# A change to a kernel

A Trainium2 kernel in raw Bass. Each change is traced through the code before it is run; then its result is given, and at the end why.

## The inputs

From the reference program:

~~~python
kernel_name = 'mk_macaron_d1_jaxref_r8_d13f30'
~~~

The reference program's inputs, by name, type and shape:

~~~text
L0_attn_inputs: float32 [4, 256, 512]
L0_attn_conv_w: float32 [3, 512, 384]
L0_attn_conv_b: float32 [384]
L0_attn_wq: float32 [128, 16, 64]
L0_attn_bq: float32 [16, 64]
L0_attn_wk: float32 [128, 16, 64]
L0_attn_bk: float32 [16, 64]
L0_attn_wv: float32 [128, 16, 64]
L0_attn_bv: float32 [16, 64]
L0_attn_wo: float32 [16, 64, 128]
L0_attn_bo: float32 [128]
L0_attn_proj_w: float32 [128, 512]
L0_attn_proj_b: float32 [512]
L0_ffn_w1: float32 [1792, 512]
L0_ffn_mean_w1: float32 [1792, 512]
L0_ffn_w2: float32 [512, 1792]
L0_ffn_mean_w2: float32 [512, 1792]
L0_ffn_w3: float32 [1792, 512]
L0_ffn_mean_w3: float32 [1792, 512]
~~~

## The kernel

This version passes the check below. Parts that the changes do not touch are left out, as marked.

~~~python
from contextlib import ExitStack
import concourse.bass as bass
from concourse import mybir
F32 = mybir.dt.float32
F32R = mybir.dt.float32r
I32 = mybir.dt.int32
I8 = mybir.dt.int8
ALU = mybir.AluOpType
ACT = mybir.ActivationFunctionType
AX_X = mybir.AxisListType.X
P = 128
BANK = 512
TOK = 1024
DM = 512
INTER = 1792
SEQS = 4
SEQ = TOK // SEQS
HALF = 512
KT = DM // P
NT = INTER // P
HT = HALF // P
W = 128
HEADS = 16
DH = 64
HD = HEADS * DH
BLK = 128
TAPS = 3
NEG = -1e30
EPS = 1e-5
RSQRT_MAGIC = float(0x5F3759DF)
RING = 4
CH1 = NT // 2
DIFF_DVE = (5, 6)
PREFETCH = 4
SCALE = DH ** -0.5
CONV_OUT = 3 * W
AW = TAPS * KT * CONV_OUT // BANK + 2 * HD // BANK
ST = SEQ // P
MT = HD // P
GH = 8
UNITS = ST * HEADS // GH
B_CONV, B_Q, B_K, B_V, B_O = 0, 3, 3 + MT, 3 + 2 * MT, 3 + 3 * MT
F_X, F_C, F_Q, F_K, F_V, FRONT = 0, 2, 5, 9, 13, 14
def at_least(eng, sem, value):
    if not (isinstance(value, int) and value <= 0):
        eng.wait_ge(sem, value)
def macaron(nc, x_in, w_in, base_in, attw_in, bias_in, projb_in, scratch, out):
    with ExitStack() as ctx:
        def at(name, shape, offset, dt=F32):
            return nc.alloc_sbuf_tensor_at(name, [P] + shape, dt, offset=offset)
        def sem(name):
            return ctx.enter_context(nc.semaphore(name))
        COMMON = 640
        x = at("x", [TOK // P, DM], COMMON)
        o = COMMON + 4 * TOK // P * DM
        ident = at("ident", [P], o)
        ones = at("ones", [P], o + 512)
        stats = at("stats", [HT, 6], o + 1024)
        newton = at("newton", [HT], o + 1120)
        varep = at("varep", [HT], o + 1152)
        mv = at("mv", [2 * HT, 2], o + 1184)
        rstd = at("rstd", [2 * HT], o + 1504)
        abs_sum = at("abs_sum", [3, NT], o + 1248)
        abs_tot = at("abs_tot", [3], o + 1440)
        coeff = at("coeff", [3], o + 1472)
        ident_r = at("ident_r", [P], o + 1536, F32R)
        mask_r = at("mask_r", [4, BLK], o + 2048, F32R)
        projb = at("projb", [DM], o + 4096)
        bias = at("bias", [B_O + 1], o + 6144)
        o = COMMON + 22656
        w13_h = at("w13_h", [2, 2, 512], o, F32R)
        w13_l = at("w13_l", [2, 2, 512], o + 8192, F32R)
        w2_h = at("w2_h", [2, DM], o + 16384, F32R)
        w2_l = at("w2_l", [2, DM], o + 20480, F32R)
        hid = at("hid", [2, HALF], o + 24576)
        hid_h = at("hid_h", [2, HALF], o + 28672, F32R)
        hid_l = at("hid_l", [2, HALF], o + 32768, F32R)
        xT_h = at("xT_h", [KT, HALF], o + 36864, F32R)
        xT_l = at("xT_l", [KT, HALF], o + 45056, F32R)
        WTS = o + 53248
        wts = at("wts", [3, NT, 512], WTS)
        R3 = WTS + 4 * NT * 3 * 512
        sgn = at("sgn", [3, NT, 512], R3, I8)
        gates = at("gates", [NT, HALF], R3 + 21504)
        raw = at("raw", [RING, 1024], R3 + 50176)
        xn = [at("xn_a", [HT, DM], R3 + 21504), at("xn_b", [HT, DM], R3 + 57344)]
        mask_f = at("mask_f", [4, BLK], R3 + 21504 + 4 * 512 * (NT - 1))
        aw_h = at("aw_h", [AW, BANK], R3, F32R)
        aw_l = at("aw_l", [AW, BANK], R3 + 26624, F32R)
        aw_raw = at("aw_raw", [2, BANK], R3 + 53248)
        a = COMMON + 22656
        probs = at("probs", [2, GH * BLK], a)
        pT_h = at("pT_h", [2, 4 * BLK], a + 8192, F32R)
        pT_l = at("pT_l", [2, 4 * BLK], a + 12288, F32R)
        pw_h = at("pw_h", [DM], a + 16384, F32R)
        pw_l = at("pw_l", [DM], a + 18432, F32R)
        qT_h = at("qT_h", [MT, SEQ], a + 20480, F32R)
        qT_l = at("qT_l", [MT, SEQ], a + 28672, F32R)
        kT_h = at("kT_h", [MT, SEQ], a + 36864, F32R)
        kT_l = at("kT_l", [MT, SEQ], a + 45056, F32R)
        a, b, c = (WTS + (m * NT + PREFETCH) * 2048 for m in range(3))
        xp_h = at("xp_h", [KT, SEQ + 2], a, F32R)
        xp_l = at("xp_l", [KT, SEQ + 2], a + 4128, F32R)
        mraw = [at("mraw_0", [2, BANK], R3 + 61440), at("mraw_1", [2, BANK], a + 8256)]
        cT_h = at("cT_h", [2, SEQ], a + 12352, F32R)
        cT_l = at("cT_l", [2, SEQ], a + 14400, F32R)
        cv = at("cv", [SEQ], a + 16448)
        vt_h = at("vt_h", [ST, W], a + 17472, F32R)
        vt_l = at("vt_l", [ST, W], a + 18496, F32R)
        m_h = at("m_h", [HEADS, W], b, F32R)
        m_l = at("m_l", [HEADS, W], b + 8192, F32R)
        yT_h = at("yT_h", [SEQ], b + 16384, F32R)
        yT_l = at("yT_l", [SEQ], b + 17408, F32R)
        row_max = at("row_max", [2, GH], b + 18432)
        neg_max = at("neg_max", [2, GH], b + 18496)
        row_sum = at("row_sum", [2, GH], b + 18560)
        inv_sum = at("inv_sum", [2, GH], b + 18624)
        out_bias = at("out_bias", [1], b + 18688)
        zT_h = at("zT_h", [2, 4, ST, BLK], c, F32R)
        zT_l = at("zT_l", [2, 4, ST, BLK], c + 8192, F32R)
        xs = at("xs", [ST, DM], R3 + 57344)
        def columns(part, first, n):
            return part[:, :, :].rearrange("p c n -> p (c n)")[:, first:first + n]
        def conv_w(part, tap, k, m):
            return columns(part, (tap * KT + k) * CONV_OUT + m * W, W)
        K_COL = TAPS * KT * CONV_OUT
        Q_COL = K_COL + HD
        bank = [ctx.enter_context(nc.psum_tensor(f"bank{i}", [P, BANK], F32)) for i in range(8)]
        ps_gate, ps_up, acc = bank[0:2], bank[2:4], bank[4:8]
        ps_xT = bank[0:4]
        ps_total = bank[4]
        ps_front, ps_y, ps_turn, ps_score = bank[0:3], bank[3], bank[4:6], bank[6:8]
        ps_m = [bank[2], bank[3], bank[2], bank[3]]
        x_loaded = [sem("x_loaded_a"), sem("x_loaded_b")]
        raw_loaded = [sem(f"raw_loaded{i}") for i in range(RING)]
        diff_done = sem("diff_done")
        dve_diff = sem("dve_diff")
        sign_done = sem("sign_done")
        abs_done = sem("abs_done")
        tot_ready = sem("tot_ready")
        tot_sum = sem("tot_sum")
        const_ready = sem("const_ready")
        dve_chain = sem("dve_chain")
        xn_ready = sem("xn_ready")
        xT_done = sem("xT_done")
        xT_hi = sem("xT_hi")
        xT_lo = sem("xT_lo")
        w1_formed = sem("w1_formed")
        w3_formed = sem("w3_formed")
# ... lines 150 to 181 left out
        front_done = sem("front_done")
        front_hi = sem("front_hi")
        front_lo = sem("front_lo")
        score_done = sem("score_done")
        max_found = sem("max_found")
# ... lines 187 to 201 left out
        def chunk_slot(k):
            return k % RING, k // RING + 1
        def pool_diffs(k):
            return k + 1 - sum(1 for c in DIFF_DVE if c < k)
        def ring_steps(eng, body):
            for t in range(4):
                body(t, t, 0)
            with eng.Fori(0, (NT - 6) // 4) as j:
                for q in range(4):
                    body(j * 4 + (4 + q), 4 + q, j)
            for t in range(NT - 2, NT):
                body(t, t, 0)
        def tile_of(m, i):
            return wts[:, m, bass.ds(i, 1), :].rearrange("p a n -> p (a n)")
        def small_chunk(m, tt, j):
            k = CH1 + (m - 1) * NT + tt
            return k % RING, j + (k // RING + 1)
        def before(m):
            return CH1 + (m - 1) * NT
        def split_of(f):
            return f + 1 if f < F_C + 2 else f
# ... lines 223 to 225 left out
            def load_chunk1(k):
                at_least(sp, abs_done, k - RING + 1)
                at_least(sp, sign_done, k - RING + 1)
                slot, _ = chunk_slot(k)
                sp.dma_start(raw[:, slot, :], w_in[:, 1024 * k:1024 * (k + 1)]).then_inc(raw_loaded[slot], 16)
                sp.dma_start(wts[:, 0, 2 * k:2 * k + 2, :].rearrange("p t n -> p (t n)"),
                             base_in[:, 1024 * k:1024 * (k + 1)]).then_inc(raw_loaded[slot], 16)
            def load_small_chunk(m, t, tt, j):
                if m == 1:
                    at_least(sp, abs_done, t + (before(m) - RING + 1))
                at_least(sp, sign_done, t + (before(m) - RING + 1))
                slot, _ = small_chunk(m, tt, j)
                cols = bass.ds(t * 512 + m * NT * 512, 512)
                sp.dma_start(raw[:, slot, 0:512], w_in[:, cols]).then_inc(raw_loaded[slot], 16)
                sp.dma_start(tile_of(m, t), base_in[:, cols]).then_inc(raw_loaded[slot], 16)
            def load_attw_chunk(c, slot):
                at_least(sp, aw_hi, c - 1)
                at_least(sp, aw_lo, c - 1)
                sp.dma_start(aw_raw[:, slot, :], attw_in[:, bass.ds(c * BANK, BANK)]).then_inc(aw_loaded[slot], 16)
            def load_attw(c0, c1, first):
                if first:
                    sp.wait_ge(sign_done, before(3))
                for c in range(c0, c0 + 2):
                    load_attw_chunk(c, c % 2)
                with sp.Fori(1, (c1 - c0) // 2) as j:
                    for q in range(2):
                        load_attw_chunk(j * 2 + (c0 + q), (c0 + q) % 2)
                if (c1 - c0) % 2:
                    load_attw_chunk(c1 - 1, (c1 - 1) % 2)
            def load_formed(i, slot, j):
                at_least(sp, w_loaded[slot], j * 16)
                sp.dma_start(wts[:, :, bass.ds(i, 1), :].rearrange("p a b n -> p a (b n)"),
                             scratch[:, bass.ds(i * 1536, 1536)].rearrange("p (a n) -> p a n", a=3)
                             ).then_inc(w_loaded[slot], 16)
# ... lines 260 to 291 left out
        def _(pool):
# ... lines 293 to 307 left out
            def small_diff(m, t, tt, j):
                slot, use = small_chunk(m, tt, j)
                pool.wait_ge(raw_loaded[slot], use * 32)
                pool.tensor_tensor(raw[:, slot, 0:512], raw[:, slot, 0:512], tile_of(m, t),
                                   ALU.subtract).then_inc(diff_done, 1)
            for m in (1, 2):
                ring_steps(pool, lambda t, tt, j: small_diff(m, t, tt, j))
            pool.wait_ge(small_loaded, 32)
            with pool.Fori(0, SEQS) as s:
                pool.wait_ge(xs_ready, s + 1)
                for t in range(ST):
# ... lines 319 to 321 left out
        def _(act):
            def sign1(k):
                if k in DIFF_DVE:
                    act.wait_ge(dve_diff, DIFF_DVE.index(k) + 1)
                else:
                    act.wait_ge(diff_done, pool_diffs(k))
                slot, _ = chunk_slot(k)
                act.activation(sgn[:, 0, 2 * k:2 * k + 2, :],
                               raw[:, slot, :].rearrange("p (t n) -> p t n", t=2), ACT.Sign).then_inc(sign_done, 1)
            def small_sign(m, t, tt, j):
                act.wait_ge(diff_done, t + (before(m) - len(DIFF_DVE) + 1))
                r = raw[:, small_chunk(m, tt, j)[0], 0:512]
                ins = act.activation(sgn[:, m, bass.ds(t, 1), :].rearrange("p a n -> p (a n)"), r, ACT.Sign)
                if m == 2:
                    ins = act.activation(r, r, ACT.Abs, accum_out=abs_sum[:, 2, bass.ds(t, 1)])
                ins.then_inc(sign_done, 1)
            def xT_high(p, first=0, last=KT):
                for k in range(first, last):
                    act.wait_ge(xT_done, KT * p + k + 1)
                    act.activation(xT_h[:, k, :], ps_xT[k][:, :], ACT.Copy).then_inc(xT_hi, 1)
            def early_high(m, t, tt):
                n = m * NT + tt
                act.wait_ge((w1_formed, w3_formed)[m], t + 1)
                at_least(act, early_done, t + (m * NT - 3))
                act.activation(w13_h[:, n % 2, n // 2 % 2, :], tile_of(m, t), ACT.Copy).then_inc(w13_hi, 1)
            def silu_store(t, tt):
                act.wait_ge(early_done, t + 1)
                act.activation(gates[:, bass.ds(t, 1), :].rearrange("p a n -> p (a n)"), bank[tt % 4][:, :],
                               ACT.Silu).then_inc(silu_done, 1)
            def w13_high(i, base, b):
                at_least(act, up_done, i + (base - NT - 1))
                act.activation(w13_h[:, b, :, :], wts[:, 0:2, bass.ds(i, 1), :].rearrange("p a b n -> p a (b n)"),
                               ACT.Copy).then_inc(w13_hi, 1)
            def w2_high(i, base, b, first):
                if first:
                    act.wait_ge(w2_formed, i + 1)
                at_least(act, down_done, i + (base - 1))
                act.activation(w2_h[:, b, :], tile_of(2, i), ACT.Copy).then_inc(w2_hi, 1)
            def hid_high(i, base, b, first):
                act.wait_ge(hid_ready, i + (base + 1))
                at_least(act, down_done, i + (base - 1))
                src = gates[:, bass.ds(i, 1), :].rearrange("p a n -> p (a n)") if first else hid[:, b, :]
                act.activation(hid_h[:, b, :], src, ACT.Copy).then_inc(hid_hi, 1)
            def silu(i, base, b):
                act.wait_ge(gate_done, i + (base - NT + 1))
                at_least(act, hid_lo, i + (base - 1))
                act.activation(hid[:, b, :], ps_gate[b][:, :], ACT.Silu).then_inc(silu_done, 1)
            def attw_high(c, slot, use):
                act.wait_ge(aw_loaded[slot], use * 16)
                act.activation(aw_h[:, bass.ds(c, 1), :].rearrange("p a n -> p (a n)"), aw_raw[:, slot, :],
                               ACT.Copy).then_inc(aw_hi, 1)
# ... lines 373 to 394 left out
            def next_half(p):
                w2_high(0, NT * p, 0, False)
                xT_high(p)
                w13_high(1, NT * p, 1)
# ... lines 399 to 406 left out
            def gate_step(t, tt, j):
                early_high(0, t, tt)
                small_sign(1, t, tt, j)
                if tt >= 2:
                    silu_store(t - 2, tt - 2)
            def up_step(t, tt, j):
                early_high(1, t, tt)
                if isinstance(t, int) and t < 2:
                    silu_store(NT - 2 + t, NT - 2 + t)
                small_sign(2, t, tt, j)
            ring_steps(act, gate_step)
            ring_steps(act, up_step)
            def down_step(i, b):
                hid_high(i, 0, b, True)
                w2_high(i, 0, b, True)
# ... lines 422 to 431 left out
            def high(out, in_, bias_column=None):
                if bias_column is None:
                    return act.activation(out, in_, ACT.Copy)
                return act.activation(out, in_, ACT.Identity, bias=bias_column)
            def front(n, f):
                act.wait_ge(front_done, n * FRONT + (f + 1))
                src = ps_front[f % 3]
                if f < F_C:
                    ins = high(xp_h[:, 2 * f:2 * f + 2, 1:SEQ + 1], src[:, :].rearrange("p (k n) -> p k n", k=2))
                elif f < F_Q:
                    m = f - F_C
                    ins = high(cT_h[:, m, :], src[:, 0:SEQ], bias[:, B_CONV + m:B_CONV + m + 1])
                elif f < F_V:
                    part, col = (qT_h, B_Q) if f < F_K else (kT_h, B_K)
                    for e in range(2):
                        m = (f - F_Q) % 4 * 2 + e
                        ins = high(part[:, m, :], src[:, e * SEQ:(e + 1) * SEQ], bias[:, col + m:col + m + 1])
                else:
                    ins = high(vt_h[:, :, :].rearrange("p b n -> p (b n)"), src[:, 0:SEQ])
                ins.then_inc(front_hi, 1)
# ... lines 452 to 461 left out
            def probs_high(s, u):
                for e in range(2):
                    act.wait_ge(turn_done, s * 2 * UNITS + (2 * u + e + 1))
                    high(pT_h[:, e, :], ps_turn[e][:, :]).then_inc(turn_hi, 1)
            def z_high(s, u):
                for e in range(2):
                    act.wait_ge(z_done, s * 2 * UNITS + (2 * u + e + 1))
                    high(zT_h[:, e, :, u % ST, :], ps_turn[e][:, :].rearrange("p (k n) -> p k n", k=4)).then_inc(z_hi, 1)
            def y_high(s):
                act.wait_ge(y_done, s + 1)
                high(yT_h[:, :], ps_y[:, 0:SEQ], out_bias[:, :]).then_inc(y_hi, 1)
            def attend(s, n, after):
                def fronts(first, last):
                    if n is not None:
                        for f in range(first, last):
                            front(n, f)
# ... lines 478 to 496 left out
                z_high(s, 3)
                fronts(F_K + 3, F_V)
                y_high(s)
                fronts(F_V, FRONT)
                if after is not None:
                    for f in range(F_X, F_C):
                        front(after, f)
            act.wait_ge(w_saved, 16 * NT)
            act.wait_ge(w2_lo, 2 * NT)
            act.wait_ge(small_loaded, 32)
            for f in range(F_X, F_C):
                front(0, f)
            for q in range(4):
                act.wait_ge(m_done, q + 1)
                high(m_h[:, 4 * q:4 * q + 4, :].rearrange("p a n -> p (a n)"), ps_m[q][:, :]).then_inc(m_hi, 1)
            act.wait_ge(down_done, 2 * NT)
            act.wait_ge(aw_loaded[AW % 2], 16 * (AW // 2 + 1))
            high(pw_h[:, :], aw_raw[:, AW % 2, :]).then_inc(aw_hi, 1)
            for f in range(F_C, FRONT):
                if f != F_C + 2:
                    front(0, f)
            for f in range(F_X, F_C):
                front(1, f)
            act.wait_ge(bias_ready, 1)
            with act.Fori(0, SEQS - 2) as s:
                attend(s, s + 1, s + 2)
            attend(SEQS - 2, SEQS - 1, None)
            attend(SEQS - 1, None, None)
            act.wait_ge(w_loaded[0], 16)
            w13_high(0, 2 * NT, 0)
            xT_high(2, KT - 1)
            act.wait_ge(x_attended, 2 * HT)
            w2_high(0, 2 * NT, 0, False)
            act.wait_ge(w_loaded[1], 16)
            w13_high(1, 2 * NT, 1)
            passes(2, True)
            passes(3, False)
        @block.vector
        def _(dve):
            chain = [0]
            def link(ins):
                chain[0] += 1
                ins.then_inc(dve_chain, 1)
                dve.wait_ge(dve_chain, chain[0])
            def norm_sums(p):
                for t in range(HT):
                    last = dve.bn_stats(stats[:, t, :], x[:, HT * p + t, :])
                link(last)
            def norm_stats(p):
                half = slice(HT * p, HT * (p + 1))
                v, r, w = varep[:, :], rstd[:, half], newton[:, :]
                dve.memset(v, EPS)
                for t in range(HT):
                    last = dve.bn_aggr(mv[:, HT * p + t, :], stats[:, t, :])
                link(last)
                link(dve.tensor_tensor(v, mv[:, half, 1], v, ALU.add))
                link(dve.tensor_scalar(r.bitcast(I32), v.bitcast(I32), -0.5, RSQRT_MAGIC, ALU.mult, ALU.add))
                for _ in range(3):
                    link(dve.scalar_tensor_tensor(out=w, in0=r, scalar=-0.5, in1=r, op0=ALU.mult, op1=ALU.mult))
                    link(dve.tensor_tensor(w, w, v, ALU.mult))
                    link(dve.scalar_tensor_tensor(out=r, in0=w, scalar=1.5, in1=r, op0=ALU.add, op1=ALU.mult))
            def normalise(p, first=0, last=HT):
                for t in range(first, last):
                    i = HT * p + t
                    ins = dve.tensor_scalar(xn[p][:, t, :], x[:, i, :], mv[:, i, 0:1], rstd[:, i:i + 1],
                                            ALU.subtract, ALU.mult)
                if last == HT:
                    ins.then_inc(xn_ready, 1)
            def xT_low(p, first=0, last=KT):
                for k in range(first, last):
                    dve.wait_ge(xT_hi, KT * p + k + 1)
                    dve.tensor_tensor(xT_l[:, k, :], ps_xT[k][:, :], xT_h[:, k, :].bitcast(F32),
                                      ALU.subtract).then_inc(xT_lo, 1)
            def sum_abs1(k):
                slot, use = chunk_slot(k)
                if k in DIFF_DVE:
                    dve.wait_ge(raw_loaded[slot], 32 * use)
                    r = raw[:, slot, :].rearrange("p (t n) -> p t n", t=2)
                    dve.tensor_tensor(r, r, wts[:, 0, 2 * k:2 * k + 2, :], ALU.subtract).then_inc(dve_diff, 1)
                    dve.wait_ge(dve_diff, DIFF_DVE.index(k) + 1)
                else:
                    dve.wait_ge(diff_done, pool_diffs(k))
                dve.tensor_reduce(abs_sum[:, 0, k:k + 1], raw[:, slot, :], AX_X, ALU.add,
                                  apply_absolute_value=True).then_inc(abs_done, 1)
            def small_sum(t, tt, j):
                dve.wait_ge(diff_done, t + (before(1) - len(DIFF_DVE) + 1))
                dve.tensor_reduce(abs_sum[:, 1, bass.ds(t, 1)], raw[:, small_chunk(1, tt, j)[0], 0:512],
                                  AX_X, ALU.add, apply_absolute_value=True).then_inc(abs_done, 1)
            def form(m, i, done):
                dve.scalar_tensor_tensor(out=tile_of(m, i), in0=sgn[:, m, bass.ds(i, 1), :].rearrange("p a n -> p (a n)"),
                                         scalar=coeff[:, m:m + 1], in1=tile_of(m, i), op0=ALU.mult,
                                         op1=ALU.add).then_inc(done, 1)
            def early_low(m, t, tt):
                n = m * NT + tt
                dve.wait_ge(w13_hi, t + (m * NT + 1))
                at_least(dve, early_done, t + (m * NT - 3))
                dve.tensor_tensor(w13_l[:, n % 2, n // 2 % 2, :], tile_of(m, t),
                                  w13_h[:, n % 2, n // 2 % 2, :].bitcast(F32), ALU.subtract).then_inc(w13_lo, 1)
            def w13_low(i, base, b):
                dve.wait_ge(w13_hi, i + (base + NT + 1))
                dve.tensor_tensor(w13_l[:, b, :, :], wts[:, 0:2, bass.ds(i, 1), :].rearrange("p a b n -> p a (b n)"),
                                  w13_h[:, b, :, :].bitcast(F32), ALU.subtract).then_inc(w13_lo, 1)
            def w2_low(i, base, b):
                dve.wait_ge(w2_hi, i + (base + 1))
                dve.tensor_tensor(w2_l[:, b, :], tile_of(2, i),
                                  w2_h[:, b, :].bitcast(F32), ALU.subtract).then_inc(w2_lo, 1)
            def hidden_early(t, tt):
                dve.wait_ge(silu_done, t + 1)
                dve.wait_ge(early_done, t + (NT + 1))
                h = gates[:, bass.ds(t, 1), :].rearrange("p a n -> p (a n)")
                dve.tensor_tensor(h, h, bank[(NT + tt) % 4][:, :], ALU.mult).then_inc(hid_ready, 1)
            def hidden_early_low(i, b):
                dve.wait_ge(hid_hi, i + 1)
                dve.tensor_tensor(hid_l[:, b, :], gates[:, bass.ds(i, 1), :].rearrange("p a n -> p (a n)"),
                                  hid_h[:, b, :].bitcast(F32), ALU.subtract).then_inc(hid_lo, 1)
            def hidden(i, base, b):
                dve.wait_ge(silu_done, i + (base + 1))
                dve.wait_ge(up_done, i + (base - NT + 1))
                h = hid[:, b, :]
                dve.tensor_tensor(h, h, ps_up[b][:, :], ALU.mult).then_inc(hid_ready, 1)
                dve.wait_ge(hid_hi, i + (base + 1))
                dve.tensor_tensor(hid_l[:, b, :], h, hid_h[:, b, :].bitcast(F32), ALU.subtract).then_inc(hid_lo, 1)
            def attw_low(c, slot):
                dve.wait_ge(aw_hi, c + 1)
                high, low = (v[:, bass.ds(c, 1), :].rearrange("p a n -> p (a n)") for v in (aw_h, aw_l))
                dve.tensor_tensor(low, aw_raw[:, slot, :], high.bitcast(F32), ALU.subtract).then_inc(aw_lo, 1)
            def low(out, in_, high, bias_column=None):
                if bias_column is None:
                    return dve.tensor_tensor(out, in_, high.bitcast(F32), ALU.subtract)
                return dve.scalar_tensor_tensor(out=out, in0=in_, scalar=bias_column, in1=high.bitcast(F32),
                                                op0=ALU.add, op1=ALU.subtract)
            def sequence_norm(n):
                for t in range(ST):
                    i = bass.ds(n * ST + t, 1)
                    ins = dve.tensor_scalar(xs[:, t, :], x[:, i, :].rearrange("p a n -> p (a n)"),
                                            mv[:, i, 0:1].rearrange("p a n -> p (a n)"), rstd[:, i],
                                            ALU.subtract, ALU.mult)
                ins.then_inc(xs_ready, 1)
            def front(n, f):
                if f == F_C + 2:
                    dve.wait_ge(front_done, n * FRONT + (f + 1))
                else:
                    dve.wait_ge(front_hi, n * (FRONT - 1) + split_of(f))
                src = ps_front[f % 3]
                if f < F_C:
                    ins = low(xp_l[:, 2 * f:2 * f + 2, 1:SEQ + 1], src[:, :].rearrange("p (k n) -> p k n", k=2),
                              xp_h[:, 2 * f:2 * f + 2, 1:SEQ + 1])
                elif f < F_C + 2:
                    m = f - F_C
                    ins = low(cT_l[:, m, :], src[:, 0:SEQ], cT_h[:, m, :], bias[:, B_CONV + m:B_CONV + m + 1])
                elif f == F_C + 2:
                    ins = dve.tensor_scalar(cv[:, :], src[:, 0:SEQ], bias[:, B_CONV + 2:B_CONV + 3], None, ALU.add)
                elif f < F_V:
                    hi, lo, col = (qT_h, qT_l, B_Q) if f < F_K else (kT_h, kT_l, B_K)
                    for e in range(2):
                        m = (f - F_Q) % 4 * 2 + e
                        ins = low(lo[:, m, :], src[:, e * SEQ:(e + 1) * SEQ], hi[:, m, :], bias[:, col + m:col + m + 1])
                else:
                    ins = low(vt_l[:, :, :].rearrange("p b n -> p (b n)"), src[:, 0:SEQ],
                              vt_h[:, :, :].rearrange("p b n -> p (b n)"))
                ins.then_inc(front_lo, 1)
            def maxima(s, u):
                for e in range(2):
                    dve.wait_ge(score_done, s * 2 * UNITS + (2 * u + e + 1))
                    ins = dve.tensor_reduce(row_max[:, u % 2, 4 * e:4 * e + 4],
                                            ps_score[e][:, :].rearrange("p (k n) -> p k n", k=4), AX_X, ALU.max)
                ins.then_inc(max_found, 1)
                dve.wait_ge(max_found, s * UNITS + (u + 1))
                dve.tensor_scalar(neg_max[:, u % 2, :], row_max[:, u % 2, :], -SCALE, None,
                                  ALU.mult).then_inc(max_ready, 1)
            def probabilities(s, u):
                dve.wait_ge(exp_done, s * 2 * UNITS + (2 * u + 2))
                dve.reciprocal(inv_sum[:, u % 2, :], row_sum[:, u % 2, :]).then_inc(sum_inverted, 1)
                dve.wait_ge(sum_inverted, s * UNITS + (u + 1))
                p = probs[:, u % 2, :].rearrange("p (h n) -> p h n", h=GH)
                dve.tensor_tensor(p, p, inv_sum[:, u % 2, :].unsqueeze(2).broadcast_to([P, GH, BLK]),
                                  ALU.mult).then_inc(norm_done, 1)
            def probs_low(s, u):
                for e in range(2):
                    dve.wait_ge(turn_hi, s * 2 * UNITS + (2 * u + e + 1))
                    low(pT_l[:, e, :], ps_turn[e][:, :], pT_h[:, e, :]).then_inc(turn_lo, 1)
            def z_low(s, u):
                for e in range(2):
                    dve.wait_ge(z_hi, s * 2 * UNITS + (2 * u + e + 1))
                    low(zT_l[:, e, :, u % ST, :], ps_turn[e][:, :].rearrange("p (k n) -> p k n", k=4),
                        zT_h[:, e, :, u % ST, :]).then_inc(z_lo, 1)
            def y_low(s):
                dve.wait_ge(y_hi, s + 1)
                low(yT_l[:, :], ps_y[:, 0:SEQ], yT_h[:, :], out_bias[:, :]).then_inc(y_lo, 1)
            def output(s):
                dve.wait_ge(x_biased, s * ST + ST)
                for b in range(ST):
                    dve.wait_ge(out_done, s * ST + (b + 1))
                    tile = x[:, bass.ds(s * ST + b, 1), :].rearrange("p a n -> p (a n)")
                    dve.tensor_tensor(tile, ps_turn[b][:, :], tile, ALU.add).then_inc(x_attended, 1)
            def attend(s, n, after):
                def fronts(first, last):
                    if n is not None:
                        for f in range(first, last):
                            front(n, f)
                probabilities(s, 0)
                norm_ahead = n is not None and after is None
                if norm_ahead:
                    dve.wait_ge(x_attended, HT)
                    norm_sums(0)
                fronts(F_C, F_C + 1)
                maxima(s, 1)
                probs_low(s, 0)
                if norm_ahead:
                    norm_stats(0)
                probabilities(s, 1)
                fronts(F_C + 1, F_C + 2)
                z_low(s, 0)
                maxima(s, 2)
                probs_low(s, 1)
                fronts(F_C + 2, F_Q)
                probabilities(s, 2)
                z_low(s, 1)
                fronts(F_Q, F_Q + 1)
                maxima(s, 3)
                fronts(F_Q + 1, F_Q + 2)
                probs_low(s, 2)
                probabilities(s, 3)
                fronts(F_Q + 2, F_Q + 3)
                z_low(s, 2)
                fronts(F_Q + 3, F_K + 1)
                probs_low(s, 3)
                if n is None:
                    xT_low(2, 0, KT - 1)
                fronts(F_K + 1, F_K + 3)
                z_low(s, 3)
                fronts(F_K + 3, F_V)
                if after is not None:
                    sequence_norm(after)
                y_low(s)
                fronts(F_V, FRONT)
                if n is not None:
                    maxima(n, 0)
                if after is not None:
                    for f in range(F_X, F_C):
                        front(after, f)
                if norm_ahead:
                    normalise(0)
                if n is None:
                    w13_low(0, 2 * NT, 0)
                    xT_low(2, KT - 1)
                output(s)
            def first_front():
                dve.wait_ge(w_saved, 16 * NT)
                for part in (xp_h, xp_l):
                    for column in (0, SEQ + 1):
                        dve.memset(part[:, :, column:column + 1].bitcast(F32), 0.0)
                for f in range(F_X, F_C):
                    front(0, f)
                for q in range(4):
                    dve.wait_ge(m_hi, q + 1)
                    high, low_part = (v[:, 4 * q:4 * q + 4, :].rearrange("p a n -> p (a n)") for v in (m_h, m_l))
                    low(low_part, ps_m[q][:, :], high).then_inc(m_lo, 1)
            def step(i, base, b, split=True):
                if base == NT:
                    attw_low(i - 1, 1 - b)
                if split:
                    w13_low(i, base, b)
                hidden(i - 1, base, 1 - b)
                w2_low(i, base, b)
            def passes(p, carry_on):
                base = NT * p
                if p == 1:
                    dve.wait_ge(x_updated, HT)
                    norm_sums(0)
                step(1, base, 1, False)
                if p == 2:
                    norm_sums(1)
                with dve.Fori(1, NT // 2) as j:
                    step(j * 2, base, 0)
                    step(j * 2 + 1, base, 1)
                if p == 1:
                    norm_stats(0)
                    sequence_norm(0)
                if p == 2:
                    norm_stats(1)
                    normalise(1)
                if carry_on:
                    w13_low(0, base + NT, 0)
                hidden(NT - 1, base, 1)
                if carry_on:
                    next_half(p + 1)
                if p == 1:
                    first_front()
                update_x(p)
            def next_half(p):
                w2_low(0, NT * p, 0)
                xT_low(p)
                w13_low(1, NT * p, 1)
            def update_x(p):
                for t in range(HT):
                    if t == HT - 1:
                        dve.wait_ge(down_done, NT * (p + 1))
                    else:
                        dve.wait_ge(down_tile, (HT - 1) * p + t + 1)
                    tile = x[:, HT * p % (2 * HT) + t, :]
                    dve.scalar_tensor_tensor(out=tile, in0=acc[t][:, :], scalar=0.5, in1=tile, op0=ALU.mult,
                                             op1=ALU.add).then_inc(x_updated, 1)
            def total(m, n):
                dve.tensor_reduce(abs_tot[:, m:m + 1], abs_sum[:, m, 0:n], AX_X, ALU.add).then_inc(tot_ready, 1)
            def mean(m):
                dve.wait_ge(tot_sum, m + 1)
                link(dve.tensor_scalar(coeff[:, m:m + 1], ps_total[:, m:m + 1], 1.0 / (INTER * DM), None, ALU.mult))
            dve.wait_ge(x_loaded[0], 16)
            norm_sums(0)
            norm_stats(0)
            normalise(0)
            for k in range(CH1):
                sum_abs1(k)
                if k == 2:
                    xT_low(0)
            dve.wait_ge(abs_done, CH1)
            total(0, CH1)
            mean(0)
            dve.wait_ge(sign_done, CH1)
            def gate_step(t, tt, j):
                if tt + 1 < NT:
                    form(0, t + 1, w1_formed)
                early_low(0, t, tt)
                small_sum(t, tt, j)
                if isinstance(t, int) and t == 3:
                    dve.wait_ge(x_loaded[1], 16)
                    norm_sums(1)
            form(0, 0, w1_formed)
            ring_steps(dve, gate_step)
            dve.wait_ge(abs_done, before(2))
            total(1, NT)
            mean(1)
            dve.wait_ge(sign_done, before(2))
            def up_step(t, tt, j):
                if tt + 1 < NT:
                    form(1, t + 1, w3_formed)
                early_low(1, t, tt)
                if tt == NT - 1:
                    dve.wait_ge(sign_done, before(3))
                    total(2, NT)
                if tt >= 2:
                    hidden_early(t - 2, tt - 2)
                if isinstance(t, int) and t == 3:
                    norm_stats(1)
            form(1, 0, w3_formed)
            ring_steps(dve, up_step)
            mean(2)
            hidden_early(NT - 2, NT - 2)
            def down_step(i, b):
                form(2, i, w2_formed)
                hidden_early_low(i, b)
                w2_low(i, 0, b)
            down_step(0, 0)
            hidden_early(NT - 1, NT - 1)
            down_step(1, 1)
            normalise(1, 0, HT // 2)
            with dve.Fori(1, NT // 2) as j:
                down_step(j * 2, 0)
                down_step(j * 2 + 1, 1)
            normalise(1, HT // 2, HT)
            w13_low(0, NT, 0)
            next_half(1)
            update_x(0)
            passes(1, False)
            dve.wait_ge(aw_hi, AW + 1)
            low(pw_l[:, :], aw_raw[:, AW % 2, :], pw_h[:, :]).then_inc(aw_lo, 1)
            dve.wait_ge(small_loaded, 32)
            front(0, F_C)
            dve.wait_ge(x_updated, 2 * HT)
            sequence_norm(1)
            norm_sums(1)
            norm_stats(1)
            front(0, F_C + 1)
            dve.wait_ge(bias_sum, 1)
            dve.tensor_tensor(out_bias[:, :], ps_turn[0][:, 0:1], bias[:, B_O:B_O + 1], ALU.add).then_inc(bias_ready, 1)
            for f in range(F_C + 2, FRONT):
                front(0, f)
            for f in range(F_X, F_C):
                front(1, f)
            maxima(0, 0)
            with dve.Fori(0, SEQS - 2) as s:
                attend(s, s + 1, s + 2)
            attend(SEQS - 2, SEQS - 1, None)
            attend(SEQS - 1, None, None)
            w2_low(0, 2 * NT, 0)
            w13_low(1, 2 * NT, 1)
            passes(2, True)
            passes(3, False)
        @block.tensor
        def _(pe):
            def product3(out, lhs, rhs, start, stop):
                pe.matmul(out, lhs[0], rhs[0], start=start, stop=False)
                pe.matmul(out, lhs[0], rhs[1], start=False, stop=False)
                return pe.matmul(out, lhs[1], rhs[0], start=False, stop=stop)
            def transpose_x(p):
                pe.wait_ge(xn_ready, p + 1)
                if p % 2:
                    pe.wait_ge(silu_done, NT * p)
                    pe.wait_ge(hid_ready, NT * p)
                turn_x(p, 0, KT)
            def turn_x(p, first, last_k):
                for k in range(first, last_k):
                    for t in range(HT):
                        last = pe.transpose(ps_xT[k][:, t * P:(t + 1) * P], xn[p % 2][:, t, k * P:(k + 1) * P],
                                            ident[:, :])
                    last.then_inc(xT_done, 1)
            def width_product(out, b, m):
                for k in range(KT):
                    last = product3(out, [w[:, b, m, k * P:(k + 1) * P] for w in (w13_h, w13_l)],
                                    [v[:, k, :] for v in (xT_h, xT_l)], k == 0, k == KT - 1)
                return last
            def early_product(m, t, tt):
                n = m * NT + tt
                pe.wait_ge(w13_lo, t + (m * NT + 1))
                if m and tt >= 4:
                    pe.wait_ge(hid_ready, t - 3)
                else:
                    at_least(pe, silu_done, t + (m * NT - 3))
                if isinstance(t, int) and t == NT - 2:
                    sum_total(m + 1)
                out = bank[n % 4][:, :]
                for k in range(KT):
                    last = product3(out, [w[:, n % 2, n // 2 % 2, k * P:(k + 1) * P] for w in (w13_h, w13_l)],
                                    [v[:, k, :] for v in (xT_h, xT_l)], k == 0, k == KT - 1)
                last.then_inc(early_done, 1)
            def sum_total(m):
                pe.wait_ge(tot_ready, m + 1)
                pe.matmul(ps_total[:, m:m + 1], ones[:, :], abs_tot[:, m:m + 1],
                          start=True, stop=True).then_inc(tot_sum, 1)
            def gate_up(i, base, b):
                pe.wait_ge(w13_lo, i + (base + NT + 1))
                at_least(pe, silu_done, i + (base - 1))
                width_product(ps_gate[b][:, :], b, 0).then_inc(gate_done, 1)
                at_least(pe, hid_ready, i + (base - 1))
                width_product(ps_up[b][:, :], b, 1).then_inc(up_done, 1)
            def down(i, base, b, start, stop):
                pe.wait_ge(w2_lo, i + (base + 1))
                pe.wait_ge(hid_lo, i + (base + 1))
                if start:
                    at_least(pe, x_updated, HT * (base // NT))
                for t in range(HT):
                    ins = product3(acc[t][:, :], [h[:, b, t * P:(t + 1) * P] for h in (hid_h, hid_l)],
                                    [w[:, b, :] for w in (w2_h, w2_l)], start, stop)
                    if t == HT - 1:
                        ins.then_inc(down_done, 1)
                    elif stop:
                        ins.then_inc(down_tile, 1)
            def passes(p, carry_on):
                base = NT * p
                pe.wait_ge(xT_lo, KT * (p + 1))
                gate_up(0, base, 0)
                gate_up(1, base, 1)
                down(0, base, 0, True, False)
                with pe.Fori(1, NT // 2) as j:
                    gate_up(j * 2, base, 0)
                    down(j * 2 - 1, base, 1, False, False)
                    gate_up(j * 2 + 1, base, 1)
                    down(j * 2, base, 0, False, False)
                if carry_on:
                    transpose_x(p + 1)
                if p == 1:
                    first_front()
                down(NT - 1, base, 1, False, True)
            def front_bank(n, f):
                before = f - 3 if f >= 3 else -1 - (FRONT - 1 - f) % 3
                at_least(pe, front_lo, n * FRONT + (before + 1))
                return ps_front[f % 3]
            def turn_tokens(n):
                pe.wait_ge(xs_ready, n + 1)
                for f in range(F_X, F_C):
                    dst = front_bank(n, f)
                    for k in range(2):
                        for b in range(ST):
                            last = pe.transpose(dst[:, (k * ST + b) * P:(k * ST + b + 1) * P],
                                                xs[:, b, (2 * f + k) * P:(2 * f + k + 1) * P], ident[:, :])
                    last.then_inc(front_done, 1)
            def conv(n, m, first=0, last=KT):
                dst = front_bank(n, F_C + m) if first == 0 else ps_front[(F_C + m) % 3]
                for k in range(first, last):
                    if m == 0:
                        pe.wait_ge(front_lo, n * FRONT + (F_X + k // 2 + 1))
                    for tap in range(TAPS):
                        ins = product3(dst[:, 0:SEQ], [conv_w(w, tap, k, m) for w in (aw_h, aw_l)],
                                       [v[:, k, tap:tap + SEQ] for v in (xp_h, xp_l)],
                                       k == 0 and tap == 0, k == KT - 1 and tap == TAPS - 1)
                if last == KT:
                    ins.then_inc(front_done, 1)
            def heads_of(n, f):
                c, col = (0, Q_COL) if f < F_K else (1, K_COL)
                pe.wait_ge(front_lo, n * FRONT + (F_C + c + 1))
                dst = front_bank(n, f)
                for e in range(2):
                    m = (f - F_Q) % 4 * 2 + e
                    last = product3(dst[:, e * SEQ:(e + 1) * SEQ], [columns(w, col + m * P, P) for w in (aw_h, aw_l)],
                                    [v[:, c, :] for v in (cT_h, cT_l)], True, True)
                last.then_inc(front_done, 1)
            def turn_values(n):
                pe.wait_ge(front_lo, n * FRONT + (F_C + 3))
                dst = front_bank(n, F_V)
                for b in range(ST):
                    last = pe.transpose(dst[:, b * BLK:(b + 1) * BLK], cv[:, b * BLK:(b + 1) * BLK], ident[:, :])
                last.then_inc(front_done, 1)
            def scores(s, u, parities=(0, 1)):
                g, b = u // ST, u % ST
                pe.wait_ge(front_lo, s * FRONT + (F_K + 2 * g + 2))
                for e in parities:
                    rows, dst = slice(e * DH, (e + 1) * DH), ps_score[e]
                    at_least(pe, exp_done, s * 2 * UNITS + (2 * u + e - 1))
                    pe.matmul(dst[:, :], ident_r[:, :], mask_r[:, :, :].rearrange("p a n -> p (a n)"),
                              start=True, stop=False)
                    for k in range(4):
                        last = product3(dst[:, k * BLK:(k + 1) * BLK],
                                        [v[rows, 4 * g + k, b * BLK:(b + 1) * BLK] for v in (qT_h, qT_l)],
                                        [v[rows, 4 * g + k, b * BLK:(b + 1) * BLK] for v in (kT_h, kT_l)],
                                        False, k == 3)
                    last.then_inc(score_done, 1)
            def turn_probs(s, u):
                pe.wait_ge(norm_done, s * UNITS + (u + 1))
                for e in range(2):
                    if u:
                        pe.wait_ge(z_lo, s * 2 * UNITS + (2 * u + e - 1))
                    for k in range(4):
                        last = pe.transpose(ps_turn[e][:, k * BLK:(k + 1) * BLK],
                                            probs[:, u % 2, (4 * e + k) * BLK:(4 * e + k + 1) * BLK], ident[:, :])
                    last.then_inc(turn_done, 1)
            def attended(s, u):
                if u == 0:
                    pe.wait_ge(front_lo, s * FRONT + FRONT)
                for e in range(2):
                    pe.wait_ge(turn_lo, s * 2 * UNITS + (2 * u + e + 1))
                    product3(ps_turn[e][:, :], [v[:, u % ST, :] for v in (vt_h, vt_l)],
                             [v[:, e, :] for v in (pT_h, pT_l)], True, True).then_inc(z_done, 1)
            def group_output(s, g):
                for e in range(2):
                    pe.wait_ge(z_lo, s * 2 * UNITS + (4 * g + 3 + e))
                    for k in range(4):
                        h = GH * g + 4 * e + k
                        last = product3(ps_y[:, 0:SEQ], [v[:, h, :] for v in (m_h, m_l)],
                                        [v[:, e, k, :, :].rearrange("p b n -> p (b n)") for v in (zT_h, zT_l)],
                                        h == 0, h == HEADS - 1)
                if g:
                    last.then_inc(y_done, 1)
            def project(s):
                pe.wait_ge(y_lo, s + 1)
                for b in range(ST):
                    product3(ps_turn[b][:, :], [v[:, b * BLK:(b + 1) * BLK] for v in (yT_h, yT_l)],
                             [v[:, :] for v in (pw_h, pw_l)], True, True).then_inc(out_done, 1)
            def attend(s, n, after):
                ahead = n is not None
                if ahead:
                    conv(n, 0)
                else:
                    pe.wait_ge(xn_ready, 3)
                    turn_x(2, 0, 2)
                scores(s, 1)
                turn_probs(s, 0)
                if ahead:
                    conv(n, 1)
                attended(s, 0)
                if ahead:
                    conv(n, 2, 0, KT // 2)
                scores(s, 2)
                turn_probs(s, 1)
                if ahead:
                    conv(n, 2, KT // 2, KT)
                attended(s, 1)
                if ahead:
                    heads_of(n, F_Q)
                scores(s, 3)
                if ahead:
                    heads_of(n, F_Q + 1)
                turn_probs(s, 2)
                group_output(s, 0)
                attended(s, 2)
                if ahead:
                    for f in range(F_Q + 2, F_K + 2):
                        heads_of(n, f)
                if not ahead:
                    turn_x(2, 2, KT - 1)
                turn_probs(s, 3)
                if ahead:
                    heads_of(n, F_K + 2)
                attended(s, 3)
                if ahead:
                    heads_of(n, F_K + 3)
                if ahead:
                    scores(n, 0, (0,))
                group_output(s, 1)
                if ahead:
                    turn_values(n)
                    scores(n, 0, (1,))
                if after is not None:
                    turn_tokens(after)
                if not ahead:
                    pe.wait_ge(y_lo, s + 1)
                    turn_x(2, KT - 1, KT)
                project(s)
            def first_front():
                pe.wait_ge(silu_done, 2 * NT)
                turn_tokens(0)
                pe.wait_ge(hid_ready, 2 * NT)
                for q in range(4):
                    g, e = q // 2, q % 2
                    rows = slice(e * DH, (e + 1) * DH)
                    pe.wait_ge(mraw_loaded[g], 16)
                    at_least(pe, m_lo, q - 1)
                    for k in range(4):
                        cols = slice(k * W, (k + 1) * W)
                        last = pe.matmul(ps_m[q][:, cols], mraw[g][rows, 0, cols], mraw[g][rows, 1, cols],
                                         start=True, stop=True)
                    last.then_inc(m_done, 1)
            pe.wait_ge(const_ready, 3)
            transpose_x(0)
            sum_total(0)
            pe.wait_ge(xT_lo, KT)
            for m in range(2):
                ring_steps(pe, lambda t, tt, j: early_product(m, t, tt))
# ... lines 1115 to 1139 left out
            scores(0, 0, (1,))
            with pe.Fori(0, SEQS - 2) as s:
                attend(s, s + 1, s + 2)
            attend(SEQS - 2, SEQS - 1, None)
            attend(SEQS - 1, None, None)
            passes(2, True)
            passes(3, False)
def kernel(**inputs):
# ... lines 1148 to 1151 left out
    def inner_cols(w):
        return w.reshape(NT, P, KT, P).transpose(3, 0, 2, 1).reshape(P, NT, DM)
    def inner_rows(w):
        return w.reshape(DM, NT, P).transpose(2, 1, 0)
    def columns(v):
        return v.reshape(-1, P).T
# ... lines 1158 to 1162 left out
    arrays = {
        "x": a["attn_inputs"].reshape(TOK, DM),
        "w": _np.concatenate([inner_cols(a["ffn_w1"]), inner_cols(a["ffn_w3"]), inner_rows(a["ffn_w2"])],
                             axis=1).reshape(P, 3 * NT * DM),
        "base": _np.concatenate([inner_cols(a["ffn_mean_w1"]), inner_cols(a["ffn_mean_w3"]),
                                 inner_rows(a["ffn_mean_w2"])], axis=1).reshape(P, 3 * NT * DM),
        "attw": _np.concatenate([v.reshape(P, -1) for v in attw], axis=1),
        "bias": _np.concatenate(biases, axis=1),
# ... lines 1171 to 1174 left out
    args = [nc.dram_tensor(n, v.shape, F32, kind="ExternalInput").ap() for n, v in arrays.items()]
    scratch = nc.dram_tensor("formed_weights", (P, NT * 3 * DM), F32, kind="Internal").ap()
    out = nc.dram_tensor("out", (TOK, DM), F32, kind="ExternalOutput").ap()
    macaron(nc, *args, scratch, out)
    r = _run(nc, [arrays], core_ids=[0])
    return r.results[0]["out"].reshape(SEQS, SEQ, DM)
~~~

## The check

Each version is built for the chip and then run in the instruction-level simulator with its race detector on. The run must end, and the outputs must be finite and agree with the reference within bounds. A version can fail by a data race, a semaphore race, a deadlock, NaN or inf, wrong values, a read of memory that it has not written, or a refusal by the build. The simulator fills memory that was never written with NaN and refuses most reads of bytes that still belong to an earlier tile.

## Change 1, to the kernel above

~~~diff
--- before.py
+++ after.py
@@ -83,7 +83,8 @@
         sgn = at("sgn", [3, NT, 512], R3, I8)
         gates = at("gates", [NT, HALF], R3 + 21504)
         raw = at("raw", [RING, 1024], R3 + 50176)
-        xn = [at("xn_a", [HT, DM], R3 + 21504), at("xn_b", [HT, DM], R3 + 57344)]
+        xn = [at(f"xn_{p}", [HT, DM], R3 + place)
+              for p, place in enumerate((21504, 57344, 57344, 21504))]
         mask_f = at("mask_f", [4, BLK], R3 + 21504 + 4 * 512 * (NT - 1))
         aw_h = at("aw_h", [AW, BANK], R3, F32R)
         aw_l = at("aw_l", [AW, BANK], R3 + 26624, F32R)
@@ -557,7 +558,7 @@
                     link(dve.scalar_tensor_tensor(out=r, in0=w, scalar=1.5, in1=r, op0=ALU.add, op1=ALU.mult))
             def normalise(p, first=0, last=HT):
                 for t in range(first, last):
-                    i = HT * p + t
+                    i = HT * p % (2 * HT) + t
                     ins = dve.tensor_scalar(xn[p][:, t, :], x[:, i, :], mv[:, i, 0:1], rstd[:, i:i + 1],
                                             ALU.subtract, ALU.mult)
                 if last == HT:
@@ -716,6 +717,8 @@
                 maxima(s, 3)
                 fronts(F_Q + 1, F_Q + 2)
                 probs_low(s, 2)
+                if norm_ahead:
+                    normalise(2)
                 probabilities(s, 3)
                 fronts(F_Q + 2, F_Q + 3)
                 z_low(s, 2)
@@ -735,8 +738,6 @@
                 if after is not None:
                     for f in range(F_X, F_C):
                         front(after, f)
-                if norm_ahead:
-                    normalise(0)
                 if n is None:
                     w13_low(0, 2 * NT, 0)
                     xT_low(2, KT - 1)
@@ -775,7 +776,7 @@
                     sequence_norm(0)
                 if p == 2:
                     norm_stats(1)
-                    normalise(1)
+                    normalise(3)
                 if carry_on:
                     w13_low(0, base + NT, 0)
                 hidden(NT - 1, base, 1)
@@ -898,7 +899,7 @@
             def turn_x(p, first, last_k):
                 for k in range(first, last_k):
                     for t in range(HT):
-                        last = pe.transpose(ps_xT[k][:, t * P:(t + 1) * P], xn[p % 2][:, t, k * P:(k + 1) * P],
+                        last = pe.transpose(ps_xT[k][:, t * P:(t + 1) * P], xn[p][:, t, k * P:(k + 1) * P],
                                             ident[:, :])
                     last.then_inc(xT_done, 1)
             def width_product(out, b, m):
@@ -1048,6 +1049,7 @@
                     conv(n, 0)
                 else:
                     pe.wait_ge(xn_ready, 3)
+                    pe.wait_ge(front_lo, SEQS * FRONT)
                     turn_x(2, 0, 2)
                 scores(s, 1)
                 turn_probs(s, 0)
~~~

### Trace

1. Hunks in order.
 - `xn` becomes four tensors: xn_0 and xn_3 at R3+21504, xn_1 and xn_2 at R3+57344, each 4·512·4 = 8192 bytes.
 - `normalise` indexes x, mv and rstd by `HT * p % (2 * HT) + t`.
 - VectorE `attend` gains `normalise(2)` after `probs_low(s, 2)`.
 - The old `normalise(0)` after the `after` fronts goes.
 - `passes(2)` calls `normalise(3)`.
 - `turn_x` reads `xn[p]`.
 - TensorE `attend` adds `pe.wait_ge(front_lo, SEQS * FRONT)` before `turn_x(2, 0, 2)`, which writes banks 0 and 1.

2. Indices. The expression groups as (HT·p) % 8: p=0→0, 1→4, 2→0, 3→4. So `normalise(2)` reads x, mv and rstd 0..3 and `normalise(3)` reads 4..7, as the old calls 0 and 1 did. `turn_x` gets p = 0, 1, 2, 3, matching writers 0, 1, 2, 3. The first two have the old addresses, so the early phase is the same.

3. Who owns xn_2's bytes, R3+57344..65536, during attend(2, 3, None)? `xs` has R3+57344..61440 and `mraw_0` R3+61440..65536. `aw_raw` ends at R3+57344 exactly, and aw_h/aw_l end at R3+53248. So only xs and mraw_0 matter.

4. Could xs still be read? Its last writer is `sequence_norm(3)`, at loop trip s=1 with after=3; the attend with s=2 has after None and writes no xs. The reader is `turn_tokens(3)` on TensorE, which increments front_done to 43 and 44. ScalarE `front(3, 1)` waits for front_done 3·14+2 = 44, then raises front_hi. VectorE `front(3, 1)` waits for front_hi 3·13+2 = 41 at the end of trip s=1. The overwrite comes a trip later, hence after both xs transposes. Pool waits on xs_ready in partly unseen lines; the visible `x_biased` wait points to x, but the unseen lines are not decided here.

5. mraw_0: TensorE waits `mraw_loaded[g]` and raises m_done; ScalarE waits m_done and raises m_hi; VectorE waits m_hi up to 4 in `first_front`. Both the load and the matmul reads precede the overwrite.

6. Are the new position's inputs ready? For s=2, `dve.wait_ge(x_attended, HT)` needs 4: outputs 0 and 1 give 2 each. `norm_sums(0)` follows, then `norm_stats(0)` after `probs_low(s, 0)`. Each step there ends in `link`, which waits on dve_chain, so the same-engine visibility hazard that the Trainium skill describes on its VectorE page is covered. `normalise(2)` comes later. Sequences 2 and 3 use mv 4..7, untouched by it.

7. Does the early xn_ready=3 let TensorE into banks 0 and 1 too soon? Formerly xn_ready 3 came after all fronts of n=3. Now it comes before F_Q+2 onward, whose results still pass through banks 0..2. The added wait asks for front_lo 56. VectorE raises it 14 times per sequence: 0..1 in the prior trip, 2..13 in attend(2). Reaching 56 means that `front(3, 13)` and every earlier one has finished reading, and each waited on ScalarE's front_hi except cv, which ScalarE skips. Banks 0, 1 and 2 are free. Bank 3 still waits `pe.wait_ge(y_lo, s + 1)`.

8. Can 56 be reached? VectorE reaches `fronts(F_V, FRONT)` of attend(2) using TensorE's `turn_values(3)`, group outputs and y, all issued in TensorE's attend(2), before the new wait. No cycle follows; the count is met exactly.

9. xT_h coincides with kT_h (both base+36864). ScalarE's placement of most of `xT_high(2)` is left out, but its program order is unchanged, and `turn_x(2, 0, 2)` still precedes `scores(3, 1)` on TensorE. The earlier normalise gives ScalarE no new freedom beyond xT_done timing.

10. xn_3's bytes, R3+21504..29696, cover the tail of aw_h and the head of aw_l. Their TensorE readers are conv and heads_of up to n=3, closed by front_lo 56 on VectorE itself, long before pass 2.

11. xn_ready: the calls with last==HT make 1, 2, 3, 4. `transpose_x(3)` waits 4, plus silu_done and hid_ready 3·NT.

12. Forecast: no fault on the printed lines. The riskiest access is TensorE's write to banks 0 and 1 by `turn_x(2, 0, 2)`, closed by `pe.wait_ge(front_lo, SEQS * FRONT)`; next is xn_2 over xs, closed by VectorE's front_hi wait. The version is expected to pass.

Verdict before the run: it passes the check (chance of passing: 93 in 100).

### Result

The version passed the check.

## Why change 1 passed

A near version failed with a data race:

~~~text
PsumBankConflict: PSUM bank conflict (core 0): PE WRITE(bank1) and the earlier Activation READ(bank1) both use PSUM bank 1, partitions 0-31, and nothing orders them: the earlier instruction is Activation instruction #434 and engine PE is only synchronized with Activation instructions through #433.
Prior Instruction I-1482 : ACT Activation wait:S[front_done]>=56 out=[dt.float32r@vt_h_101_set:[[256, 128], [1, 256]]] in=[dt.float32@bank1_set:[[512, 128], [1, 256]], 0, 1, 0] func=ActivationFunctionType.Copy  update:S[front_hi]++1
[cut]
~~~

From that version to this one:

~~~diff
--- before.py
+++ after.py
@@ -1050,4 +1050,5 @@
                 else:
                     pe.wait_ge(xn_ready, 3)
+                    pe.wait_ge(front_lo, SEQS * FRONT)
                     turn_x(2, 0, 2)
                 scores(s, 1)
~~~

The exposed place is bank 1 on entering `attend(SEQS - 1, None, None)`. The code's rule is that TensorE may write a front bank only after its last readers; the Trainium skill's PSUM page makes simultaneous access by two engines to one bank and quadrant a collision, and asks for a semaphore guard.

`turn_x(2, 0, 2)` writes banks 0 and 1. Front 13 of sequence 3 (`F_V`) uses `ps_front[13 % 3]`, also bank 1. In the kernel before the change, `normalise(0)` stood after that front in VectorE's order, so `pe.wait_ge(xn_ready, 3)` covered its reads. `normalise(2)` now runs before `fronts(F_Q + 2, F_Q + 3)`, so that count proves nothing about front 13.

The near version lacks only the `front_lo` wait. Its message names Activation #434, `front_done>=56` (3·14 + 14), writing `vt_h`: front 13's read. The PE instruction is not named, but is likely the k = 1 transposes. PE knew Activation only through #433, likely `y_high(2)`, reached by `project`'s `y_lo` wait and issued just before front 13.

`pe.wait_ge(front_lo, SEQS * FRONT)` asks for 56. VectorE's front 13 supplies the 56th increment after waiting on `front_hi`, so both engines' bank 1 reads are ordered. TensorE issued `turn_values(3)` earlier, so the wait can end.

The trace in hindsight. The forecast was right, and step 7 decided it: it recounted 56 and showed that `xn_ready` 3 no longer covers the later fronts. The near run confirms the danger for bank 1. Bank 0's last front, f = 12, precedes `y_low(2)` on VectorE and was already covered by `project`'s `y_lo` wait.

Step 6 is loose in "Each step there ends in `link`", which holds of `norm_sums` and `norm_stats` as wholes but not of each instruction: `dve.memset(v, EPS)` has none, and the `bn_stats` and `bn_aggr` loops link only their last instruction.

Step 8's reachability is settled by the run. Step 4 leaves the Pool reads and step 9 ScalarE's `xT_high(2)` placement on left-out lines; the simulator pass found no fault there but settles nothing about a chip.

To carry over. When a producer's signal is moved earlier, list every other access its wait used to order by program order, here PSUM bank reads by two engines, and check that a wait on the last reader's count replaces it and can be reached.
